# A change to a kernel

A Trainium2 kernel in Tile for eight cores. Each change is traced through the code before it is run; then its result is given, and at the end why.

## The inputs

From the reference program:

~~~python
kernel_name = 'mk_xattn_ffn_d1_seqx_r2_a7e938'
~~~

The reference program's inputs, by name, type and shape, before any split over the cores:

~~~text
x: bfloat16 [8, 1024, 512]
ctx_1024: bfloat16 [8, 64, 512]
L0_xattn_Wq: bfloat16 [512, 512]
L0_xattn_bq: bfloat16 [512]
L0_xattn_Wk: bfloat16 [512, 512]
L0_xattn_bk: bfloat16 [512]
L0_xattn_Wv: bfloat16 [512, 512]
L0_xattn_bv: bfloat16 [512]
L0_xattn_Wo: bfloat16 [512, 512]
L0_xattn_bo: bfloat16 [512]
L0_ffn_w_freq_real: bfloat16 [512, 512]
L0_ffn_w_freq_imag: bfloat16 [512, 512]
L0_ffn_bias: bfloat16 [512]
~~~

## The kernel

This version passes the check below.

~~~python
import re
import ml_dtypes
import numpy as np
from concourse import bass, mybir
from concourse.libnrt import ArmIdentity, get_fabric
BF = mybir.dt.bfloat16
F32 = mybir.dt.float32
ET = mybir.EngineType
AF = mybir.ActivationFunctionType
OP = mybir.AluOpType
D = 512
ISQ = 1.0 / float(np.sqrt(32.0))
WS = ("Wq", "Wk", "Wv", "Wo")
PE_COL = 1.0 / 1950
R_LO, R_HI = 1e-30, 1e20
XN_ENG = {"DVE": 0.33}
def input_shard_spec():
    return {"L0_xattn_" + k: (("core_a", "core_b"), "hbm") for k in WS}
def rank0_of(arm):
    base = arm.logical - arm.logical % 8
    for k in range(128):
        a = ArmIdentity(k, n=128)
        if a.logical == base:
            return a.pa
def dft_tables():
    n = np.arange(D)
    ang = 2.0 * np.pi * (np.outer(n, n) % D) / D
    c, s = np.cos(ang), np.sin(ang)
    c1, s1 = c.copy(), s.copy()
    c1[0], s1[0] = 0.0, 0.0
    f1 = np.zeros((8, 128, 4, 192))
    for r in range(8):
        rows = np.array([t * 128 + 16 * r + i for t in range(4) for i in range(16)])
        blk = np.concatenate([c1[:, rows], s1[:, rows], -c1[:, rows]], axis=1)
        f1[r] = blk.reshape(4, 128, 192).transpose(1, 0, 2)
    f2 = np.concatenate([c[:, 0:257], s[:, 1:256]], axis=1).reshape(4, 128, D).transpose(1, 0, 2) / D
    return f1.astype(ml_dtypes.bfloat16), f2.astype(ml_dtypes.bfloat16)
class Op:
    def __init__(self, name, engs, fn, deps=(), prio=0.0, ready=0.0, alloc=None, uses=()):
        self.name, self.engs, self.fn, self.prio, self.ready = name, engs, fn, prio, ready
        self.deps, self.alloc, self.uses = list(deps), alloc, list(uses)
PR = {"T": 5.56, "st": 2.11, "xT": -16.61, "q": 7.42, "s": 4.48, "av": 16.65, "aT": -45.39, "wo": -8.62,
      "x1": 14.55, "f": 7.25, "fT": 1.7, "guard": 63.79, "v": -16.25, "A": 2.54, "M": -8.6, "c1": 0.4,
      "c2": -9.75, "c3": 16.18, "c4": 16.29, "c5": 13.47, "f3": 3.11, "f4": 8.54, "f5": 22.02, "f6": -17.76,
      "a6": -1.06, "a7": 31.47, "bias": 0.43, "win": 0.03}
CHUNKS = [(0, 2), (2, 2), (4, 1), (5, 1), (6, 1), (7, 1)]
FIRST = {"warm": -20, "ctx": -8.4, "bq": -8.4, "k": -7}
def priority(name, p):
    m = re.match(r"(warm|ctx|bqe?|ke?|ve?|Ae?|Mall|Me?|guard|[wt]W[qkvo]|bW|tW|loads|st|rs|xn|xT|xb|qe|q|s|ex|"
                 r"av|nm|aT|wo|re|sb|rb|xc|x1T|fi|f)(\d*)e?\d?$", name)
    g, d = m.group(1), m.group(2)
    if g == "guard":
        return p["guard"]
    if g[1:] in WS or g == "tW" or g in ("bW", "loads"):
        return -10.0
    if g in ("warm", "ctx", "bq", "bqe", "k", "ke", "v", "ve", "A", "Ae", "M", "Me", "Mall"):
        k = {"bqe": "bq", "ke": "k", "ve": "v", "Ae": "A", "Me": "M", "Mall": "M"}.get(g, g)
        return FIRST.get(k, p.get(k)) + (0.1 * int(d) if g == "A" else 0.0)
    if g in ("st", "xn", "xT", "xb"):
        c = next(i for i, (j0, n) in enumerate(CHUNKS) if j0 <= int(d[0]) < j0 + n)
    elif g in ("rs", "q", "qe", "s", "ex"):
        c = int(d[0])
    if g in ("st", "xn", "xT", "rs", "q", "qe", "s", "ex", "xb"):
        base = CHUNKS[c][0] * p["T"] + p.get(f"c{c}", 0.0)
        if g in ("st", "rs", "xn"):
            return base + p["st"] + (-7 if c == 0 else 0) + (0.5 if g == "xn" else 0)
        if g == "xT":
            return base + p["xT"] + (-7 if c == 0 else 0)
        if g == "xb":
            return base + 8
        if g in ("q", "qe"):
            return base + p["q"] + int(d[1]) + (-7.6 if c == 0 else 0)
        return base + p["s"] + 0.5 * int(d[1])
    j = int(d[0])
    base = j * p["T"] + p.get(f"a{j}", 0.0)
    if g in ("f", "fi"):
        return j * p["fT"] + p["f"] + p.get(f"f{j}", 0.0)
    return base + p[{"nm": "av", "re": "wo", "sb": "x1", "rb": "x1", "xc": "x1", "x1T": "x1"}.get(g, g)] + \
        (0.5 if g == "xc" else 0.0)
def list_schedule(ops, bufs, p=PR, lat=0.2):
    window, users = p["win"], {}
    for o in ops:
        o.prio = priority(o.name, p)
        for k in o.uses:
            users.setdefault(k, []).append(o.name)
    free, done, on, owner, order = {}, {}, {}, {p: [] for p in bufs}, []
    left = list(ops)
    while left:
        cands = []
        for o in left:
            if not all(d in done for d in o.deps):
                continue
            t_res = 0.0
            if o.alloc:
                pool, key = o.alloc
                if len(owner[pool]) >= bufs[pool]:
                    old = users[owner[pool][-bufs[pool]]]
                    if any(u not in done for u in old):
                        continue
                    t_res = max(done[u] for u in old) + lat
            for e, cost in o.engs.items():
                t = max([free.get(e, 0.0), o.ready, t_res] + [done[d] + (lat if on[d] != e else 0.0) for d in o.deps])
                bias = p["bias"] if len(o.engs) > 1 and e == "DVE" else 0.0
                cands.append((t, t + cost, o.prio, t + cost + bias, o, e))
        assert cands, [o.name for o in left]
        best = {}
        for c in cands:
            o = c[4]
            if o.name not in best or c[3] < best[o.name][3]:
                best[o.name] = c
        cands = list(best.values())
        t0 = min(c[0] for c in cands)
        e0 = min((c for c in cands if c[0] == t0), key=lambda c: c[2])[5]
        t, end, _, _, o, e = min((c for c in cands if c[5] == e0 and c[0] <= t0 + window), key=lambda c: (c[2], c[0]))
        free[e], done[o.name], on[o.name] = end, end, e
        if o.alloc:
            owner[o.alloc[0]].append(o.alloc[1])
        order.append((o, e, t))
        left.remove(o)
    return order
def kernel(tc, ins, outs):
    nc = tc.nc
    out = outs[0]
    x = ins["x"]
    ctx = ins["ctx_1024"]
    fab = get_fabric()
    f1_np, f2_np = dft_tables()
    ident_d = nc.inline_tensor(np.eye(128).astype(ml_dtypes.bfloat16), name="ident_c")
    f1_d = nc.inline_tensor(f1_np.reshape(8, 128, 768), name="f1_c")
    f2_d = nc.inline_tensor(f2_np.reshape(128, 2048), name="f2_c")
    pid = nc.partition_id([ET.SP])
    with (
        tc.sbuf_pool(name="const", bufs=1) as cp,
        tc.sbuf_pool(name="work", bufs=4) as wp,
        tc.sbuf_pool(name="slow", bufs=1) as zp,
        tc.psum_pool(name="psm", bufs=5) as psm,
        tc.psum_pool(name="psw", bufs=1) as psw,
        tc.psum_pool(name="psa", bufs=1) as psa,
    ):
        ident = cp.tile([128, 128], BF, name="ident")
        wn = {k: cp.tile([128, 256], BF, name=f"n{k}") for k in WS}
        ws = {k: cp.tile([128, 2, 128], BF, name=f"s{k}") for k in WS}
        ctxn = cp.tile([64, D], BF, name="ctxn")
        xp = [cp.tile([128, 1, D], BF, name=f"x{j}") for j in range(2)]
        xp += [cp.tile([128, 2, D], BF, name=f"xp{c}") for c in range(1, 4)]
        xt = [xp[0][:, 0, :], xp[1][:, 0, :]] + [xp[2 + c][:, u, :] for c in range(3) for u in range(2)]
        wr = cp.tile([128, 4, D], BF, name="wr")
        wi = cp.tile([128, 4, D], BF, name="wi")
        f1 = cp.tile([128, 4, 192], BF, name="f1")
        f2 = cp.tile([128, 4, D], BF, name="f2")
        brow = {k: cp.tile([1, D], BF, name="b" + k) for k in ("bq", "bv")}
        bbc = {k: cp.tile([128, D], BF, name="b" + k) for k in ("bo", "fb")}
        def wload(eng, k):
            eng.dma_start(out=wn[k][:], in_=ins["L0_xattn_" + k][:, :])
        def xload(eng, i):
            n = 1 if i < 2 else 2
            j = i if i < 2 else 2 * (i - 1)
            eng.dma_start(out=xp[i][:], in_=x[bass.ds(pid, 1), j * 128:(j + n) * 128, :].rearrange("a (c p) i -> p (a c) i", p=128))
        def row(nm):
            return ins[nm][:].rearrange("(a n) -> a n", a=1)
        nc.scalar.dma_start(out=ident[:], in_=ident_d[:, :])
        wload(nc.scalar, "Wq")
        wload(nc.scalar, "Wk")
        wload(nc.gpsimd, "Wv")
        wload(nc.gpsimd, "Wo")
        for k in ("bq", "bv"):
            nc.gpsimd.dma_start(out=brow[k][:], in_=row("L0_xattn_" + k))
        xload(nc.sync, 0)
        xload(nc.sync, 1)
        nc.sync.dma_start(out=ctxn[:], in_=ctx[bass.ds(pid, 1), :, :].rearrange("a k d -> k (a d)"))
        xload(nc.sync, 2)
        def late_loads(e):
            def load(out, in_):
                d = nc.sync.dma_start(out=out, in_=in_)
                for k in WS:
                    tc.add_manual_dep(d.ins, evac[k].ins.name,
                                      mybir.DependencyInfo(mybir.DependencyClass.Sync, mybir.DependencyReason.DATA),
                                      reason="the weights go first")
            def fl(t, name):
                load(t[:], ins[name][:, :].rearrange("(c p) i -> p c i", p=128))
            def xl(i):
                j = 2 * (i - 1)
                load(xp[i][:], x[bass.ds(pid, 1), j * 128:(j + 2) * 128, :].rearrange("a (c p) i -> p (a c) i", p=128))
            load(f1[:].rearrange("p a b -> p (a b)"), f1_d[bass.ds(pid, 1), :, :].rearrange("a p f -> p (a f)"))
            fl(wr, "L0_ffn_w_freq_real")
            fl(wi, "L0_ffn_w_freq_imag")
            load(bbc["bo"][:], row("L0_xattn_bo").to_broadcast([128, D]))
            load(f2[:].rearrange("p a b -> p (a b)"), f2_d[:, :])
            xl(3)
            load(bbc["fb"][:], row("L0_ffn_bias").to_broadcast([128, D]))
            xl(4)
        nc.scalar.preload_act_table_set("natural_log_exp_and_others")
        eps = cp.tile([128, 1], F32, name="eps")
        nc.gpsimd.memset(eps[:], 1e-5)
        ones = cp.tile([1, 128], BF, name="ones")
        nc.gpsimd.memset(ones[:], 1.0)
        junk = cp.tile([128, D], BF, name="junk")
        warm = cp.tile([128, D], BF, name="warm")
        nc.vector.memset(warm[:], 0.0)
        kbd = cp.tile([128, 4, 2, 128], BF, name="kbd")
        nc.vector.memset(kbd[:], 0.0)
        vbd = cp.tile([128, 8, 66], BF, name="vbd")
        nc.vector.memset(vbd[:], 0.0)
        nc.vector.memset(vbd[0:64, :, 32:33], 1.0)
        nc.vector.memset(vbd[64:128, :, 65:66], 1.0)
        Mall = cp.tile([128, 4, D], BF, name="Mall")
        mine = cp.tile([64, D], BF, name="mine")
        stage = [cp.tile([128, D], BF, name=f"st{j}") for j in range(8)]
        land = cp.tile([128, 7, 8, D], BF, name="land")
        xb = [cp.tile([128, D], BF, name=f"xb{j}") for j in range(8)]
        wT = {k: cp.tile([128, 4, 2, 2, 128], BF, name="t" + k) for k in WS}
        ctxT = cp.tile([128, 4, 2, 64], BF, name="ctxT")
        bqc = cp.tile([128, 4], F32, name="bqc")
        AT = cp.tile([128, 4, 128], BF, name="AT")
        ps, sb, evac = {}, {}, {}
        ops = []
        def new(pool, key, shape, dt):
            if pool == "psa":
                ps[key] = psa.tile(shape, dt, name="psa_t")
                return ps[key]
            n = int(np.prod(shape[1:]))
            ap = psm.tile([128, D], F32, name="psm_t")[:]
            if dt == BF:
                ap = ap.bitcast(BF)
            ap = ap[0:shape[0], 0:n]
            if len(shape) == 3:
                ap = ap.rearrange("p (a b) -> p a b", a=shape[1])
            ps[key] = ap
            return ap
        def add(name, engs, cost, fn, deps=(), prio=0.0, ready=0.0, alloc=None, uses=()):
            if isinstance(engs, str):
                engs = {engs: cost}
            if alloc:
                alloc = (alloc, name)
                uses = [name] + list(uses)
            ops.append(Op(name, engs, fn, deps, prio, ready, alloc, uses))
        def move(e, o, i):
            return nc.vector.tensor_copy(o, i) if e == "DVE" else nc.scalar.copy(o, i)
        EVB = {"DVE": 0.34, "ACT": 0.48}
        def transpose_op(name, rows, dst, deps, prio, ready=0.0, cols=128):
            def pe(e):
                t = new("psm", name, [128, 4, cols], BF)
                for i, r in enumerate(rows()):
                    nc.tensor.transpose(t[:, i, :], r, ident[0:cols, 0:cols])
            add(name, "PE", cols * 4 * PE_COL, pe, deps, prio, ready, alloc="psm")
            add(name + "e", EVB, 0, lambda e: move(e, dst(), ps[name][:]), [name], prio, uses=[name])
        def warm_pe(e, n=6):
            t = psw.tile([128, D], F32, name="psw_t")
            for _ in range(n):
                nc.tensor.matmul(t[:], lhsT=warm[:, 0:128], rhs=warm[:], start=True, stop=True)
        add("warm0", "PE", 2.7, warm_pe, [], -20, 0.4)
        add("warm1", "PE", 1.0, lambda e: warm_pe(e, 4), ["wWo"], -20)
        add("warm2", "PE", 0.45, lambda e: warm_pe(e, 2), ["xT0"], -20)
        for w, k in enumerate(WS):
            def w_pe(e, k=k):
                t = new("psm", "w" + k, [128, 2, 128], BF)
                for i in range(2):
                    nc.tensor.transpose(t[:, i, :], wn[k][:, i * 128:(i + 1) * 128], ident[:])
            add("w" + k, "PE", 0.22, w_pe, [], ready=(3.1, 3.3, 3.8, 4.4)[w], alloc="psm")
            add("w" + k + "e", {"DVE": .22, "ACT": .33}, 0,
                lambda e, k=k: evac.__setitem__(k, move(e, ws[k][:], ps["w" + k])), ["w" + k], uses=["w" + k])
        def w_bcast(e):
            with tc.collective(replica_groups=[list(range(8))], shared_outs=[wT[k][:] for k in WS], sems=4) as cc:
                incs = [cc.remote_dma_broadcast_einops(wT[k][:].rearrange("p a b t o -> p (a b) (t o)"),
                                                       ws[k][:].rearrange("p t o -> p (t o)"), remote_sem=cc.sems[n],
                                                       repeat="R p f -> S p R f") for n, k in enumerate(WS)]
                for n, k in enumerate(WS):
                    cc.wait_inc(cc.sems[n], incs[n], acquire=[wT[k][:]])
        add("bW", "POOL", 0.2, w_bcast, ["w" + k + "e" for k in WS])
        for n, k in enumerate(WS):
            add("t" + k, "DMA", 1.45 if n else 1.2, lambda e: None, ["t" + WS[n - 1] if n else "bW"])
        add("loads", "SP", 0.0, late_loads, ["w" + k + "e" for k in WS])
        add("tW", "POOL", 0.1, lambda e: None, ["tWo"])
        def ctx_pe(e):
            t = new("psm", "ctx", [128, 4, 64], BF)
            for i in range(4):
                nc.tensor.transpose(t[:, i, :], ctxn[:, i * 128:(i + 1) * 128], ident[0:64, 0:64])
        add("ctx", "PE", 0.22, ctx_pe, [], -8.4, 4.8, alloc="psm")
        add("ctxe0", {"ACT": .28}, 0, lambda e: move(e, ctxT[:, :, 0, :], ps["ctx"][:]), ["ctx"], -9, uses=["ctx"])
        add("ctxe1", {"ACT": .28}, 0, lambda e: move(e, ctxT[:, :, 1, :], ps["ctx"][:]), ["ctx"], -9, uses=["ctx"])
        def bq_pe(e):
            t = new("psm", "bq", [128, 4], F32)
            for i in range(4):
                nc.tensor.matmul(t[:, i:i + 1], lhsT=brow["bq"][:, i * 128:(i + 1) * 128], rhs=ones[:, 0:1],
                                 start=True, stop=True)
        add("bq", "PE", 0.18, bq_pe, [], -8.4, 4.8, alloc="psm")
        add("bqe", "DVE", 0.1, lambda e: nc.vector.tensor_copy(bqc[:], ps["bq"][:]), ["bq"], -9, uses=["bq"])
        def k_pe(e):
            t = new("psm", "k", [128, 4, 64], F32)
            for o in range(4):
                for i in range(4):
                    nc.tensor.matmul(t[:, o, :], lhsT=wT["Wk"][:, o, i // 2, i % 2, :], rhs=ctxT[:, i, 0, :],
                                     start=(i == 0), stop=(i == 3))
        def k_evac(hs):
            def fn(e):
                for h in hs:
                    dst = kbd[32 * h:32 * h + 32, :, h // 2, (h % 2) * 64:(h % 2) * 64 + 64]
                    src = ps["k"][32 * h:32 * h + 32, :, :]
                    if e == "ACT":
                        nc.scalar.mul(dst, src, ISQ)
                    else:
                        nc.vector.tensor_scalar(dst, src, ISQ, None, OP.mult)
            return fn
        add("k", "PE", 0.6, k_pe, ["ctxe0"] + ["tWk"], -7, alloc="psm")
        add("ke0", "DVE", 0.7, k_evac((0, 2)), ["k"], -7, uses=["k"])
        add("ke1", "ACT", 0.75, k_evac((1, 3)), ["k"], -7, uses=["k"])
        def v_pe(e):
            t = new("psm", "v", [128, D], F32)
            for i in range(4):
                nc.tensor.matmul(t[:], lhsT=ctxT[:, i, :, :].rearrange("p a k -> p (a k)"), rhs=wT["Wv"][:, :, i // 2, i % 2, :],
                                 start=(i == 0), stop=False)
            nc.tensor.matmul(t[:], lhsT=ones[:], rhs=brow["bv"][:], start=False, stop=True)
        def v_src(h):
            return ps["v"][64 * h:64 * h + 64].rearrange("p (u a d) -> p u a d", u=8, a=2)[:, :, h, :]
        add("v", "PE", 2560 * PE_COL, v_pe, ["ctxe0", "ctxe1"] + ["tWv"], 5, alloc="psm")
        add("ve0", EVB, 0, lambda e: move(e, vbd[0:64, :, 0:32], v_src(0)), ["v"], 5, uses=["v"])
        add("ve1", EVB, 0, lambda e: move(e, vbd[64:128, :, 33:65], v_src(1)), ["v"], 5, uses=["v"])
        def spec1(k):
            def fn(e):
                if k == 0:
                    new("psm", "A0", [128, 4, 128], F32)
                for d in range(4):
                    nc.tensor.matmul(ps["A0"][:, k, :], lhsT=wr[:, d, k * 128:(k + 1) * 128], rhs=f1[:, d, 0:128],
                                     start=(d == 0), stop=False)
                for d in range(4):
                    nc.tensor.matmul(ps["A0"][:, k, :], lhsT=wi[:, d, k * 128:(k + 1) * 128], rhs=f1[:, d, 64:192],
                                     start=False, stop=(d == 3))
            return fn
        for k in range(4):
            add(f"A{k}", "PE", 1024 * PE_COL, spec1(k), [f"A{k - 1}"] if k else [], 6 + .1 * k, 15.1,
                alloc=None if k else "psm", uses=[] if not k else ["A0"])
        add("Ae", {"DVE": .6, "ACT": .48}, 0, lambda e: move(e, AT[:], ps["A0"][:]), ["A3"], 6, uses=["A0"])
        def spec2(e):
            t = new("psm", "M", [64, D], F32)
            for a, (lo, hi) in enumerate(((0, 257), (257, 512))):
                for k in range(4):
                    nc.tensor.matmul(t[:, lo:hi], lhsT=AT[:, k, a * 64:(a + 1) * 64], rhs=f2[:, k, lo:hi],
                                     start=(k == 0), stop=(k == 3))
        qs = cp.tile([64, 256], F32, name="qs")
        def spec_e(e):
            p = ps["M"]
            nc.vector.tensor_copy(qs[:, 0:255], p[:, 257:512])
            nc.vector.tensor_copy(mine[:, 0:257:256], p[:, 0:257:256])
            nc.vector.tensor_tensor(mine[:, 1:256], p[:, 1:256], qs[:, 0:255], OP.add)
            nc.vector.tensor_tensor(mine[:, 511:256:-1], p[:, 1:256], qs[:, 0:255], OP.subtract)
        def bcast(e):
            with tc.collective(replica_groups=[list(range(8))], shared_outs=[Mall[:]], sems=1) as cc:
                inc = cc.remote_dma_broadcast_einops(Mall[:], mine[:], remote_sem=cc.sems[0],
                                                     repeat="R (t i) c -> S (R i) t c",
                                                     sizes={"t": 4, "i": 16})
                cc.wait_inc(cc.sems[0], inc, acquire=[Mall[:]])
        add("M", "PE", 2048 * PE_COL, spec2, ["Ae"], 6, 16.9, alloc="psm")
        add("Me", "DVE", 1.12, spec_e, ["M"], 6, uses=["M"])
        add("Mall", "POOL", 3.2, bcast, ["Me"], 6)
        XREADY = (3.5, 4.3, 5.5, 5.5, 17.6, 17.6, 19.0, 19.0)
        T = 4.7
        CH = list(CHUNKS)
        chunk_of = {j0 + u: (c, u) for c, (j0, n) in enumerate(CH) for u in range(n)}
        def st1(e, c, u, j):
            st = wp.tile([128, 6], F32, name="st")
            nc.vector.bn_stats(st[:], xt[j])
            nc.vector.bn_aggr(sb["mv", c][:, u, :], st[:])
        def rs1(e, c, lo, hi):
            rs = sb["rs", c][:, lo:hi, :]
            nc.scalar.activation(rs, sb["mv", c][:, lo:hi, 1:2], AF.Ln, bias=eps[:])
            nc.scalar.activation(rs, rs, AF.Exp, scale=-0.5)
        def xn(e, c, u, j):
            sb["xn", j] = wp.tile([128, D], BF, name="xn")
            eng = nc.vector if e == "DVE" else nc.gpsimd
            eng.tensor_scalar(sb["xn", j][:], xt[j], sb["mv", c][:, u, 0:1], sb["rs", c][:, u, :],
                              OP.subtract, OP.mult)
        def xb_f(e, j):
            nc.gpsimd.tensor_tensor(xb[j][:], xt[j], bbc["bo"][:], OP.add)
        def q_pe(e, c, n, h):
            t = new("psm", f"q{c}{h}", [128, 2, n], F32)
            for a in range(2):
                o = 2 * h + a
                for i in range(4):
                    nc.tensor.matmul(t[:, a, :], lhsT=wT["Wq"][:, o, i // 2, i % 2, :],
                                     rhs=sb["xT", c][:, i, :], start=(i == 0), stop=(i == 3))
        def q_ev(e, c, n, h):
            t, d = ps[f"q{c}{h}"], sb["qT", c][:, 2 * h:2 * h + 2, :]
            if e == "DVE":
                nc.vector.tensor_tensor(d, t, bqc[:, 2 * h:2 * h + 2].unsqueeze(2).to_broadcast([128, 2, n]), OP.add)
            else:
                for a in range(2):
                    nc.scalar.activation(d[:, a, :], t[:, a, :], AF.Identity, bias=bqc[:, 2 * h + a:2 * h + a + 1])
        def s_pe(e, c, n, o, w):
            t = new("psm", f"s{c}{o}", [128, 2 * w, n], F32)
            for a in range(2 * w):
                nc.tensor.matmul(t[:, a, :], lhsT=kbd[:, o + a // 2, a % 2, :], rhs=sb["qT", c][:, o + a // 2, :],
                                 start=True, stop=True)
        def s_ex(e, c, o, w):
            nc.scalar.activation(sb["ex", c][:, 2 * o:2 * o + 2 * w, :], ps[f"s{c}{o}"], AF.Exp)
        for c, (j0, nt) in enumerate(CH):
            b, n = j0 * T, nt * 128
            bl, bq_ = (-7, -7.6) if c == 0 else (b, b)
            sb["mv", c] = cp.tile([128, nt, 2], F32, name=f"mv{c}")
            sb["rs", c] = cp.tile([128, nt, 1], F32, name=f"rs{c}")
            sb["xT", c] = cp.tile([128, 4, n], BF, name=f"xT{c}")
            sb["qT", c] = cp.tile([128, 4, n], BF, name=f"qT{c}")
            sb["ex", c] = cp.tile([128, 8, n], BF, name=f"ex{c}")
            for u in range(nt):
                j = j0 + u
                add(f"st{j}", "DVE", 0.8, lambda e, c=c, u=u, j=j: st1(e, c, u, j), ["xn1"] if j > 1 else [], bl - 3, XREADY[j])
                add(f"xn{j}", XN_ENG, 0, lambda e, c=c, u=u, j=j: xn(e, c, u, j), [f"rs{c}" + (str(u) if c == 0 else "")], bl - 2.5)
                add(f"xb{j}", "POOL", 1.35, lambda e, j=j: xb_f(e, j), [], b + 8, max(XREADY[j], 15.6))
                transpose_op(f"xT{j}",
                             lambda j=j: [sb["xn", j][:, i * 128:(i + 1) * 128] for i in range(4)],
                             lambda c=c, u=u: sb["xT", c][:, :, u * 128:u * 128 + 128], [f"xn{j}"], bl - 1.5)
            if c == 0:
                for u in range(2):
                    add(f"rs{c}{u}", "ACT", 0.43, lambda e, c=c, u=u: rs1(e, c, u, u + 1), [f"st{u}"])
            else:
                add(f"rs{c}", "ACT", 0.43, lambda e, c=c, nt=nt: rs1(e, c, 0, nt), [f"st{j0 + u}" for u in range(nt)])
            for h in range(2):
                add(f"q{c}{h}", "PE", 8 * n * PE_COL, lambda e, c=c, n=n, h=h: q_pe(e, c, n, h),
                    [f"xT{j0 + u}e" for u in range(nt)] + ["tWq"], bq_ + h, alloc="psm")
                add(f"qe{c}{h}", {"DVE": .06 + .27 * nt, "ACT": .4 + .16 * nt}, 0,
                    lambda e, c=c, n=n, h=h: q_ev(e, c, n, h), [f"q{c}{h}", "bqe"], bq_ + h, uses=[f"q{c}{h}"])
            w = 2 // nt
            for o in range(0, 4, w):
                add(f"s{c}{o}", "PE", 2 * w * n * PE_COL, lambda e, c=c, n=n, o=o, w=w: s_pe(e, c, n, o, w),
                    [f"qe{c}{o // 2}", "ke0", "ke1"], b + 1 + o * .5, alloc="psm")
                add(f"ex{c}{o}", "ACT", 0.48, lambda e, c=c, o=o, w=w: s_ex(e, c, o, w),
                    [f"s{c}{o}"], b + 1 + o * .5, uses=[f"s{c}{o}"])
        def av(e, j):
            t = new("psa", f"av{j}", [128, 2, 512], F32)
            c, o = chunk_of[j][0], chunk_of[j][1] * 128
            for u in range(8):
                nc.tensor.matmul(t[:, u // 4, (u % 4) * 66:(u % 4) * 66 + 66], lhsT=sb["ex", c][:, u, o:o + 128],
                                 rhs=vbd[:, u, :], start=True, stop=True)
        rcs = cp.tile([128, 8, 2, 8], F32, name="rcs")
        okl = cp.tile([128, 128], F32, name="okl")
        okh = cp.tile([128, 128], F32, name="okh")
        nok = cp.tile([128, 1], F32, name="nok")
        bad = cp.tile([128, 1], F32, name="bad")
        landb = cp.tile([128, 7], F32, name="landb")
        badb = cp.tile([128, 8], BF, name="badb")
        nc.gpsimd.memset(landb[:], 0.0)
        def norm(e, j):
            pv = ps[f"av{j}"][:, :, 0:264].rearrange("p a (h e) -> p a h e", e=33)
            rc = rcs[:, j, :, :].unsqueeze(3)
            nc.vector.reciprocal(rc, pv[:, :, :, 32:33])
            at = sb["at", j] = wp.tile([128, D], BF, name="at")
            nc.vector.tensor_tensor(at[:].rearrange("p (a h e) -> p a h e", a=2, h=8), pv[:, :, :, 0:32],
                                    rc.to_broadcast([128, 2, 8, 32]), OP.mult)
        def wo(e, j):
            t = new("psm", f"wo{j}", [128, D], F32)
            for i in range(4):
                nc.tensor.matmul(t[:], lhsT=sb["aT", j][:, i, :], rhs=wT["Wo"][:, :, i // 2, i % 2, :], start=(i == 0), stop=(i == 3))
        def resid(e, j):
            sb["x1", j] = wp.tile([128, D], BF, name="x1")
            sm = sb["sm", j] = wp.tile([128, 1], F32, name="sm")
            nc.vector.scalar_tensor_tensor(sb["x1", j][:], ps[f"wo{j}"][:], 1.0, xb[j][:], OP.mult, OP.add, accum_out=sm[:])
        def x1b(e, j):
            sb["x1b", j] = wp.tile([128, D], BF, name="x1b")
            nc.vector.tensor_tensor(sb["x1b", j][:], sb["x1", j][:], bbc["fb"][:], OP.add)
        def rs2(e, j):
            rs = sb["rs2", j] = wp.tile([128, 1], F32, name="rs2")
            em = wp.tile([128, 1], F32, name="em")
            sq = wp.tile([128, 1], F32, name="sq")
            nc.scalar.activation(em[:], sb["sm", j][:], AF.Square, scale=1.0 / D)
            nc.scalar.activation(em[:], em[:], AF.Identity, scale=-1.0, bias=eps[:])
            nc.scalar.activation(junk[:], sb["x1", j][:], AF.Square, accum_out=sq[:])
            nc.scalar.activation(rs[:], sq[:], AF.Ln, scale=1.0 / D, bias=em[:])
            nc.scalar.activation(rs[:], rs[:], AF.Exp, scale=-0.5)
        def tr_dst(nm, j):
            sb[nm, j] = wp.tile([128, 4, 128], BF, name=nm)
            return sb[nm, j][:]
        def parts(j):
            return [(0, 512)] if j < 6 else [(0, 256), (256, 512)]
        def ffn(e, j, lo, hi):
            t = new("psm", f"f{j}{lo}", [128, D], F32)
            for i in range(4):
                nc.tensor.matmul(t[:, lo:hi], lhsT=sb["x1T", j][:, i, :], rhs=Mall[:, i, lo:hi], start=(i == 0), stop=(i == 3))
        def final(e, j, lo, hi):
            nc.vector.scalar_tensor_tensor(stage[j][:, lo:hi], ps[f"f{j}{lo}"][:, lo:hi], sb["rs2", j][:],
                                           sb["x1b", j][:, lo:hi], OP.mult, OP.add)
        for j in range(8):
            b, c = j * T + 4, chunk_of[j][0]
            add(f"av{j}", "PE", 528 * PE_COL, lambda e, j=j: av(e, j), ["ve0", "ve1"] + [f"ex{c}{o}" for o in range(0, 4, 2 // CH[c][1])],
                b, alloc="psa")
            add(f"nm{j}", "DVE", 0.89, lambda e, j=j: norm(e, j), [f"av{j}"], b, uses=[f"av{j}"])
            transpose_op(f"aT{j}", lambda j=j: [sb["at", j][:, i * 128:(i + 1) * 128] for i in range(4)],
                         lambda j=j: tr_dst("aT", j), [f"nm{j}"], b + 1)
            add(f"wo{j}", "PE", 2048 * PE_COL, lambda e, j=j: wo(e, j), [f"aT{j}e"] + ["tWo"],
                b + 2, alloc="psm")
            add(f"re{j}", "DVE", 0.62, lambda e, j=j: resid(e, j), [f"wo{j}", f"xb{j}"], b + 2, uses=[f"wo{j}"])
            add(f"rb{j}", "ACT", 1.25, lambda e, j=j: rs2(e, j), [f"re{j}"], b + 3)
            add(f"xc{j}", "DVE", 0.34, lambda e, j=j: x1b(e, j), [f"re{j}"], b + 3.5)
            transpose_op(f"x1T{j}", lambda j=j: [sb["x1", j][:, i * 128:(i + 1) * 128] for i in range(4)],
                         lambda j=j: tr_dst("x1T", j), [f"re{j}"], b + 3)
            for lo, hi in parts(j):
                add(f"f{j}{lo}", "PE", 4 * (hi - lo) * PE_COL, lambda e, j=j, lo=lo, hi=hi: ffn(e, j, lo, hi),
                    [f"x1T{j}e", "Mall"], b + 4, alloc="psm")
                add(f"fi{j}{lo}", "DVE", 0.1 + 0.56 * (hi - lo) / 512, lambda e, j=j, lo=lo, hi=hi: final(e, j, lo, hi),
                    [f"f{j}{lo}", f"rb{j}", f"xc{j}"], b + 4, uses=[f"f{j}{lo}"])
        def guard(e):
            rv = rcs[:].rearrange("p j a h -> p (j a h)")
            nc.vector.tensor_scalar(okl[:], rv, R_LO, None, OP.is_ge)
            nc.vector.scalar_tensor_tensor(okh[:], rv, R_HI, okl[:], OP.is_le, OP.mult)
            nc.vector.tensor_reduce(nok[:], okh[:], mybir.AxisListType.X, OP.add)
            nc.vector.tensor_scalar(bad[:], nok[:], -1.0, 128.0, OP.mult, OP.add)
            nc.vector.tensor_copy(badb[:, 7:8], bad[:])
        add("guard", "DVE", 1.2, guard, ["nm7"], 7 * T + 7.2)
        order = list_schedule(ops, {"psm": 5, "psa": 1})
        with tc.manual_schedule(engines={ET.PE, ET.DVE, ET.Activation, ET.Pool}):
            for o, e, t in order:
                o.fn(e)
        ends = {o.name: t + o.engs[e] for o, e, t in order}
        pieces = sorted(((j, lo, hi) for j in range(8) for lo, hi in parts(j)), key=lambda q: ends[f"fi{q[0]}{q[1]}"])
        flag_at = sum(ends[f"fi{j}{lo}"] < ends["guard"] + 0.3 for j, lo, hi in pieces)
        with tc.collective(replica_groups=[list(range(8))], shared_outs=[land[:], landb[:]], sems=len(pieces) + 1) as cc:
            sems = cc.sems
            for arm in tc.SwitchCoreId(engines=[ET.Pool], n=128):
                r = arm.logical % 8
                d = rank0_of(arm)
                if r != 0:
                    m = fab.get_dma_mask(arm.pa.rid, int(arm.pa.se_id), d.rid, int(d.se_id))
                    for n, (j, lo, hi) in enumerate(pieces + [(None, 0, 0)]):
                        if n == flag_at:
                            cc.remote_dma(landb[:, r - 1:r], bad[:], remote_sem=sems[-1],
                                          pid=d.pnc, routing_id=d.rid, dma_engine_mask=m)
                        if j is None:
                            break
                        cc.remote_dma(land[:, r - 1, j, lo:hi], stage[j][:, lo:hi], remote_sem=sems[n],
                                      pid=d.pnc, routing_id=d.rid, dma_engine_mask=m)
                else:
                    cc.wait_entry_barrier(synchronizes=[land[:], landb[:]])
                    for n, (j, lo, hi) in enumerate(pieces + [(None, 0, 0)]):
                        if n == flag_at:
                            cc.wait_inc(sems[-1], 80, acquire=[landb[:]])
                        if j is None:
                            break
                        cc.wait_inc(sems[n], 80, acquire=[land[:, :, j, lo:hi]])
        for arm in tc.SwitchCoreId(engines=[ET.SP], n=128):
            if arm.logical % 8 == 0:
                for j, lo, hi in pieces:
                    nc.sync.dma_start(out=out[0, j * 128:(j + 1) * 128, lo:hi], in_=stage[j][:, lo:hi])
                    nc.sync.dma_start(out=out[1:8, j * 128:(j + 1) * 128, lo:hi].rearrange("b p d -> p b d"),
                                      in_=land[:, :, j, lo:hi])
        onec = cp.tile([128, 1], BF, name="onec")
        nc.gpsimd.memset(onec[:], 1.0)
        nc.vector.tensor_copy(badb[:, 0:7], landb[:])
        pf = psm.tile([128, D], F32, name="psm_t")
        nc.tensor.matmul(pf[0:1, 0:8], lhsT=onec[:], rhs=badb[:], start=True, stop=True)
        cnt = cp.tile([1, 1], F32, name="cnt")
        flag = cp.tile([1, 1], mybir.dt.int32, name="flag")
        nc.vector.tensor_reduce(cnt[:], pf[0:1, 0:8], mybir.AxisListType.X, OP.add)
        nc.vector.tensor_scalar(flag[:], cnt[:], 0.0, None, OP.is_gt)
        unsafe = nc.values_load(flag[0:1, 0:1], engines=[ET.SP, ET.PE, ET.DVE, ET.Activation, ET.Pool], min_val=0, max_val=1)
        with tc.If(unsafe > 0):
            with tc.For_i(0, 8, 1) as bi:
                nc.sync.dma_start(out=ctxn[:], in_=ctx[bass.ds(bi, 1), :, :].rearrange("a k d -> k (a d)"))
                ctx_pe("")
                for a in range(2):
                    nc.vector.tensor_copy(ctxT[:, :, a, :], ps["ctx"])
                k_pe("")
                k_evac((0, 1, 2, 3))("DVE")
                v_pe("")
                nc.vector.tensor_copy(vbd[0:64, :, 0:32], v_src(0))
                nc.vector.tensor_copy(vbd[64:128, :, 33:65], v_src(1))
                with tc.For_i(0, 1024, 128) as ti:
                    xz = xp[0][:, 0, :]
                    nc.sync.dma_start(out=xz, in_=x[bass.ds(bi, 1), bass.ds(ti, 128), :].rearrange("a p i -> p (a i)"))
                    xt[0] = xz
                    CH[0] = (0, 1)
                    for k in ("xT", "qT", "ex"):
                        sb[k, 0] = sb[k, 5]
                    st1("DVE", 0, 0, 0)
                    st1("DVE", 0, 1, 0)
                    rs1("ACT", 0, 0, 2)
                    xn("DVE", 0, 0, 0)
                    xb_f("POOL", 0)
                    def flip(dst, src):
                        t = new("psm", "flip", [128, 4, 128], BF)
                        for i in range(4):
                            nc.tensor.transpose(t[:, i, :], src[:, i * 128:(i + 1) * 128], ident[:])
                        nc.vector.tensor_copy(dst, t)
                    flip(sb["xT", 0][:], sb["xn", 0][:])
                    for h in range(2):
                        q_pe("", 0, 128, h)
                        q_ev("ACT", 0, 128, h)
                    sc = psa.tile([128, 2, 512], F32, name="psa_t")
                    for o in range(4):
                        nc.tensor.matmul(sc[:, o // 2, (o % 2) * 256:(o % 2) * 256 + 256], lhsT=sb["qT", 0][:, o, :],
                                         rhs=kbd[:, o, :, :].rearrange("p a k -> p (a k)"), start=True, stop=True)
                    mx = zp.tile([128, 16], F32, name="mx")
                    sh = wr[:].rearrange("p a b -> p (a b)").bitcast(F32).rearrange("p (h k) -> p h k", k=64)
                    pz = wi[:].rearrange("p a b -> p (a b)")[:, 0:1024]
                    sv = sc[:].rearrange("p a (h k) -> p (a h) k", k=64)
                    nc.vector.tensor_reduce(mx[:], sv, mybir.AxisListType.X, OP.max)
                    nc.vector.tensor_tensor(sh, sv, mx[:].unsqueeze(2).to_broadcast([128, 16, 64]), OP.subtract)
                    nc.scalar.activation(pz, sh.rearrange("p h k -> p (h k)"), AF.Exp)
                    for g in range(2):
                        flip(sb["ex", 0][:, 4 * g:4 * g + 4, :], pz[:, g * 512:(g + 1) * 512])
                    av("", 0)
                    norm("", 0)
                    sb["aT", 0] = wp.tile([128, 4, 128], BF, name="aT")
                    flip(sb["aT", 0][:], sb["at", 0][:])
                    wo("", 0)
                    resid("", 0)
                    rs2("", 0)
                    x1b("", 0)
                    sb["x1T", 0] = wp.tile([128, 4, 128], BF, name="x1T")
                    flip(sb["x1T", 0][:], sb["x1", 0][:])
                    ffn("", 0, 0, 512)
                    oz = stage[0] = xp[1][:, 0, :]
                    final("", 0, 0, 512)
                    nc.sync.dma_start(out=out[bass.ds(bi, 1), bass.ds(ti, 128), :].rearrange("a p i -> p (a i)"), in_=oz)
~~~

## The check

Each version is built for the chip and then run in the instruction-level simulator with its race detector on. The run must end, and the outputs must be finite and agree with the reference within bounds. A version can fail by a data race, a semaphore race, a deadlock, NaN or inf, wrong values, a read of memory that it has not written, or a refusal by the build. The simulator fills memory that was never written with NaN and refuses most reads of bytes that still belong to an earlier tile. Tile gives a tile its slot at its first write; tiles of one tag take their slots in the order in which the code first writes them, while other ready work may be reordered; a deadlock over slots is found when the kernel is built.

## Change 1, to the kernel above

~~~diff
--- before.py
+++ after.py
@@ -43,7 +43,7 @@
       "x1": 14.55, "f": 7.25, "fT": 1.7, "guard": 63.79, "v": -16.25, "A": 2.54, "M": -8.6, "c1": 0.4,
       "c2": -9.75, "c3": 16.18, "c4": 16.29, "c5": 13.47, "f3": 3.11, "f4": 8.54, "f5": 22.02, "f6": -17.76,
       "a6": -1.06, "a7": 31.47, "bias": 0.43, "win": 0.03}
-CHUNKS = [(0, 2), (2, 2), (4, 1), (5, 1), (6, 1), (7, 1)]
+CHUNKS = [(0, 1), (1, 1), (2, 2), (4, 1), (5, 1), (6, 1), (7, 1)]
 FIRST = {"warm": -20, "ctx": -8.4, "bq": -8.4, "k": -7}
 def priority(name, p):
     m = re.match(r"(warm|ctx|bqe?|ke?|ve?|Ae?|Mall|Me?|guard|[wt]W[qkvo]|bW|tW|loads|st|rs|xn|xT|xb|qe|q|s|ex|"
@@ -63,13 +63,13 @@
     if g in ("st", "xn", "xT", "rs", "q", "qe", "s", "ex", "xb"):
         base = CHUNKS[c][0] * p["T"] + p.get(f"c{c}", 0.0)
         if g in ("st", "rs", "xn"):
-            return base + p["st"] + (-7 if c == 0 else 0) + (0.5 if g == "xn" else 0)
+            return base + p["st"] + (-7 if c < 2 else 0) + (0.5 if g == "xn" else 0)
         if g == "xT":
-            return base + p["xT"] + (-7 if c == 0 else 0)
+            return base + p["xT"] + (-7 if c < 2 else 0)
         if g == "xb":
             return base + 8
         if g in ("q", "qe"):
-            return base + p["q"] + int(d[1]) + (-7.6 if c == 0 else 0)
+            return base + p["q"] + int(d[1]) + (-7.6 if c < 2 else 0)
         return base + p["s"] + 0.5 * int(d[1])
     j = int(d[0])
     base = j * p["T"] + p.get(f"a{j}", 0.0)
@@ -168,7 +168,6 @@
         xload(nc.sync, 0)
         xload(nc.sync, 1)
         nc.sync.dma_start(out=ctxn[:], in_=ctx[bass.ds(pid, 1), :, :].rearrange("a k d -> k (a d)"))
-        xload(nc.sync, 2)
         def late_loads(e):
             def load(out, in_):
                 d = nc.sync.dma_start(out=out, in_=in_)
@@ -181,6 +180,7 @@
             def xl(i):
                 j = 2 * (i - 1)
                 load(xp[i][:], x[bass.ds(pid, 1), j * 128:(j + 2) * 128, :].rearrange("a (c p) i -> p (a c) i", p=128))
+            xl(2)
             load(f1[:].rearrange("p a b -> p (a b)"), f1_d[bass.ds(pid, 1), :, :].rearrange("a p f -> p (a f)"))
             fl(wr, "L0_ffn_w_freq_real")
             fl(wi, "L0_ffn_w_freq_imag")
@@ -250,7 +250,7 @@
                 nc.tensor.matmul(t[:], lhsT=warm[:, 0:128], rhs=warm[:], start=True, stop=True)
         add("warm0", "PE", 2.7, warm_pe, [], -20, 0.4)
         add("warm1", "PE", 1.0, lambda e: warm_pe(e, 4), ["wWo"], -20)
-        add("warm2", "PE", 0.45, lambda e: warm_pe(e, 2), ["xT0"], -20)
+        add("warm2", "PE", 0.45, lambda e: warm_pe(e, 2), ["wWo"], -20)
         for w, k in enumerate(WS):
             def w_pe(e, k=k):
                 t = new("psm", "w" + k, [128, 2, 128], BF)
@@ -352,7 +352,7 @@
         add("M", "PE", 2048 * PE_COL, spec2, ["Ae"], 6, 16.9, alloc="psm")
         add("Me", "DVE", 1.12, spec_e, ["M"], 6, uses=["M"])
         add("Mall", "POOL", 3.2, bcast, ["Me"], 6)
-        XREADY = (3.5, 4.3, 5.5, 5.5, 17.6, 17.6, 19.0, 19.0)
+        XREADY = (3.5, 4.1, 11.2, 11.2, 17.6, 17.6, 19.0, 19.0)
         T = 4.7
         CH = list(CHUNKS)
         chunk_of = {j0 + u: (c, u) for c, (j0, n) in enumerate(CH) for u in range(n)}
@@ -402,17 +402,13 @@
             sb["ex", c] = cp.tile([128, 8, n], BF, name=f"ex{c}")
             for u in range(nt):
                 j = j0 + u
-                add(f"st{j}", "DVE", 0.8, lambda e, c=c, u=u, j=j: st1(e, c, u, j), ["xn1"] if j > 1 else [], bl - 3, XREADY[j])
-                add(f"xn{j}", XN_ENG, 0, lambda e, c=c, u=u, j=j: xn(e, c, u, j), [f"rs{c}" + (str(u) if c == 0 else "")], bl - 2.5)
+                add(f"st{j}", "DVE", 0.8, lambda e, c=c, u=u, j=j: st1(e, c, u, j), ["xn0"] if j == 1 else ["xn1"] if j > 1 else [], bl - 3, XREADY[j])
+                add(f"xn{j}", XN_ENG, 0, lambda e, c=c, u=u, j=j: xn(e, c, u, j), [f"rs{c}"], bl - 2.5)
                 add(f"xb{j}", "POOL", 1.35, lambda e, j=j: xb_f(e, j), [], b + 8, max(XREADY[j], 15.6))
                 transpose_op(f"xT{j}",
                              lambda j=j: [sb["xn", j][:, i * 128:(i + 1) * 128] for i in range(4)],
                              lambda c=c, u=u: sb["xT", c][:, :, u * 128:u * 128 + 128], [f"xn{j}"], bl - 1.5)
-            if c == 0:
-                for u in range(2):
-                    add(f"rs{c}{u}", "ACT", 0.43, lambda e, c=c, u=u: rs1(e, c, u, u + 1), [f"st{u}"])
-            else:
-                add(f"rs{c}", "ACT", 0.43, lambda e, c=c, nt=nt: rs1(e, c, 0, nt), [f"st{j0 + u}" for u in range(nt)])
+            add(f"rs{c}", "ACT", 0.43, lambda e, c=c, nt=nt: rs1(e, c, 0, nt), [f"st{j0 + u}" for u in range(nt)])
             for h in range(2):
                 add(f"q{c}{h}", "PE", 8 * n * PE_COL, lambda e, c=c, n=n, h=h: q_pe(e, c, n, h),
                     [f"xT{j0 + u}e" for u in range(nt)] + ["tWq"], bq_ + h, alloc="psm")
@@ -503,7 +499,7 @@
             nc.vector.tensor_reduce(nok[:], okh[:], mybir.AxisListType.X, OP.add)
             nc.vector.tensor_scalar(bad[:], nok[:], -1.0, 128.0, OP.mult, OP.add)
             nc.vector.tensor_copy(badb[:, 7:8], bad[:])
-        add("guard", "DVE", 1.2, guard, ["nm7"], 7 * T + 7.2)
+        add("guard", "DVE", 1.2, guard, [f"nm{j}" for j in range(8)], 7 * T + 7.2)
         order = list_schedule(ops, {"psm": 5, "psa": 1})
         with tc.manual_schedule(engines={ET.PE, ET.DVE, ET.Activation, ET.Pool}):
             for o, e, t in order:
@@ -567,10 +563,9 @@
                     xt[0] = xz
                     CH[0] = (0, 1)
                     for k in ("xT", "qT", "ex"):
-                        sb[k, 0] = sb[k, 5]
+                        sb[k, 0] = sb[k, 6]
                     st1("DVE", 0, 0, 0)
-                    st1("DVE", 0, 1, 0)
-                    rs1("ACT", 0, 0, 2)
+                    rs1("ACT", 0, 0, 1)
                     xn("DVE", 0, 0, 0)
                     xb_f("POOL", 0)
                     def flip(dst, src):
~~~

### Trace

1. The hunks in order.
- `CHUNKS`: seven chunks; tile j maps to chunk 0,1,2,2,3,4,5,6. Shapes of `mv`, `rs`, `xT`, `qT`, `ex` and op names change.
- `priority`: offsets now for `c < 2`.
- `xload(nc.sync, 2)` removed; `xl(2)` placed first in `late_loads`: tile `xp[2]`, hence `xt[2]`, `xt[3]`.
- `warm2` depends on `wWo`: pool `psw`.
- `XREADY`: model times.
- `st1` depends on `xn0`; `xn{j}` depends on `rs{c}`; one `rs{c}` per chunk.
- `guard` depends on all `nm{j}`: `rcs`.
- Fallback: `sb[k, 6]`, one `st1`, `rs1(..., 0, 1)`.

2. Names and priorities. Does `priority` parse every new name? `rs0`..`rs6` give `c = int(d[0])` in 0..6, within `CHUNKS`. `q01`: digits "01", c = 0, `d[1]` = 1. `qe61`: the alternation tries `qe` first, digits "61". With nt = 1, `w = 2 // nt` = 2, so o takes 0 and 2: `s00`, `s02`, `ex62`. For c = 2, w = 1 and o = 0..3. `c6` is absent from `PR` and `p.get(f"c{c}", 0.0)` returns 0. `av{j}` depends on `ex{c}{o}` for `range(0, 4, 2 // CH[c][1])`: j = 0 gives `ex00`, `ex02`; j = 3 gives `ex20`..`ex23`; j = 7 gives `ex60`, `ex62`. All exist.

3. Shapes for chunk 0 and 1, n = 128. `q_pe` takes `[128, 2, 128]` fp32, 256 of 512 columns. `s_pe` takes `[128, 4, 128]` fp32, 512 columns, one bank; each matmul has `start=True, stop=True`, so the cleared bits affect no open sum. a = 3, o = 2 reads `kbd[:, 3, 1, :]` and `qT[:, 3, :]`, in range. `s_ex` writes `ex[:, 0:4]` and `ex[:, 4:8]`, covering all 8. `av` for j = 1 gets `chunk_of[1]` = (1, 0), offset 0. `xT{j}e` writes `[:, :, 0:128]` of a tile 128 wide. `st1` for j = 1 writes `mv1[:, 0, :]`, and `rs1(e, 1, 0, 1)` reads `mv1[:, 0:1, 1:2]`. Space: `xT`, `qT`, `ex` still total 8 tiles of tokens; the only growth is padding on two small tiles.

4. The moved load. Who writes `xp[2]` before its first read? Previously the DMA was traced before everything. Now it is traced when `o.fn(e)` of op `loads` runs in `for o, e, t in order`. The readers are `st2`, `st3`, `xn2`, `xn3`, `xb2`, `xb3`. None lists `loads` in `deps`: `st2` has only `["xn1"]` and `ready` 11.2. Dependency tracking follows traced order, so correctness needs `loads` placed in `order` before `st2`. The address: `xl(2)` gives `j = 2 * (2 - 1)` = 2, rows 256:512, the same rows as the removed `xload`, where n = 2 and j = 2.

5. Place of `loads` in `order`. Its deps are `w{k}e` for four weights. `wWq`, `wWk`, `wWv`, `wWo` are ready at 3.1, 3.3, 3.8, 4.4, priority -10. `warm0` holds PE from 0.4 to 3.1. `wWq` runs 3.1–3.32, `wWk` to about 3.54, `wWv` 3.8–4.02, `wWo` from 4.4 unless `xT0` (ready after `xn0`) takes PE briefly. `st0` runs on DVE 3.5–4.3, `rs0` on ACT 4.5–4.93, `xn0` 5.13–5.46, so `xT0` cannot start before 5.66, and `wWo` runs 4.4–4.62. Its evacuation starts after 4.8 on DVE or ACT and finishes near 5.0–5.3. `loads` on "SP" becomes a candidate at about 5.3–5.5. The scheduler always takes the engine of the smallest start `t0` and an op within 0.03 of it, so `loads` is emitted long before any op with start 11.2. `xb2` has ready `max(11.2, 15.6)`. The load is traced before every reader, and Tile places the read-after-write wait on the DMA.

6. Can the manual dependency of `xl(2)` close a cycle? `load` makes the DMA wait on each `evac[k]`. The evacuations wait on `w{k}` transposes, which wait on the weight DMAs and `psm` slots; none needs `xp[2]`. `evac[k]` is filled before `late_loads` runs, since `loads` depends on those ops. On the SP queue `xl(2)` sits after `xload` 0, 1 and `ctxn`, which have no waits, and before the later loads, which wait on the same evacuations. On DVE, the evacuation is emitted ahead of `st2` by step 5, so `st2` blocking DVE cannot hold it back.

7. `warm2`. It now follows `wWo`, beside `warm1`. Each call makes a new `psw_t` tile in a one-slot pool; the tile is only written by PE matmuls, which complete in program order per the Trainium skill page "TensorE: Matmul & The Clock Gate". The operand `warm` was set by `memset`. No reader exists to race.

8. Slots under the new order. `psm` (5) and `psa` (1) are modelled: an allocating op waits until all `uses` of the tile `bufs` back are scheduled, so emission order frees each slot before reuse. The `wp` tags with 4 slots (`st`, `xn`, `at`, `aT`, `x1`, `sm`, `em`, `sq`, `x1b`, `rs2`, `x1T`) are not modelled. Here a deadlock needs a fifth tile of a tag written before the first one's last reader is emitted, in a way that blocks that reader. `st` is read at once by `bn_aggr`. `xn0` is read by `xT0` near 5.7; `xn4` cannot come before 17.6. For `x1b`, `rs2`, `x1T`: `f{j}` waits on `Mall`, which follows `M` (16.9–17.95), `Me` (to about 19.3) and 3.2 on POOL, about 22.7. Tile 4 starts at 17.6: `st4` 18.4, `rs3` 19.0, `xn4` 19.6, `xT4e` about 20.5, q and evacuation about 21.6, scores and exp about 22.9, `av4` and `nm4` about 24.5, `re4` near 27. So `re4`, the fifth `x1`, comes well after `f0` and `fi0` can start near 23. `fi0` has priority 7.25 against `re4` at 22.24 − 8.62 = 13.6, so DVE prefers it. For later tiles `f{j}` follows its own chain directly; `f5` at priority 37.8 may lag, but only tiles 4–7 remain, which is four slots, provided `fi1`..`fi3` (priorities 9–15.5) are emitted before `re5`..`re7`, which the times support. The exact order is not computed by hand; a slot deadlock is possible but not shown.

9. `guard` reads all of `rcs` (128 values). With every `nm{j}` as a dependency each `rcs[:, j]` is written before the read; shifted priorities cannot let it run after `nm7` alone. `flag_at` counts pieces in 0..10; sender and receiver use the same loop, `sems` stays 11, the constant 80 is untouched.

10. Fallback branch, built even if not taken. `sb[k, 6]` is tile 7's chunk, n = 128, matching `q_pe("", 0, 128, h)`. `mv0` is now `[128, 1, 2]`; the removed `st1("DVE", 0, 1, 0)` would have indexed u = 1 out of range, and `rs1("ACT", 0, 0, 1)` fits `rs0` of `[128, 1, 1]`. `chunk_of[0]` = (0, 0) gives offset 0 in `av`. `xn` reads `rs[:, 0, :]`, written just before.

11. Forecast. No fault is certain. The riskiest new access is `st2` reading `xp[2]` with no listed dependency on `loads`; it is closed by `XREADY = (3.5, 4.1, 11.2, 11.2, ...)`, which places it after `loads` near 5.4. The remaining risk is a slot deadlock in the unmodelled `wp` tags, which step 8 finds unlikely. The version should pass.

Verdict before the run: it passes the check (chance of passing: 85 in 100).

### Result

The version passed the check.

## Why change 1 passed

A near version read memory that it had not written, or went out of bounds:

~~~text
concourse.bass_interp.WorkerFailure: Worker process crashed during simulation: 1 (exit code 1), 2 (exit code 1), 3 (exit code 1), 4 (exit code 1), 5 (exit code 1), 6 (exit code 1), 7 (exit code 1), 8 (exit code 1)
Worker 1 raised RuntimeError: Attempt to read data for sbuf tensor rcs_224 (id: 97) accessed memory that's partially uninitialized
(The other workers' errors are in this exception's `raised`, and on stderr.)
~~~

From that version to this one:

~~~diff
--- before.py
+++ after.py
@@ -500,5 +500,5 @@
             nc.vector.tensor_scalar(bad[:], nok[:], -1.0, 128.0, OP.mult, OP.add)
             nc.vector.tensor_copy(badb[:, 7:8], bad[:])
-        add("guard", "DVE", 1.2, guard, ["nm7"], 7 * T + 7.2)
+        add("guard", "DVE", 1.2, guard, [f"nm{j}" for j in range(8)], 7 * T + 7.2)
         order = list_schedule(ops, {"psm": 5, "psa": 1})
         with tc.manual_schedule(engines={ET.PE, ET.DVE, ET.Activation, ET.Pool}):
~~~

The weakest place is `guard`, which reads all of `rcs`, `[128, 8, 2, 8]`, through `rv` (8·2·8 = 128 values per partition), while each `norm` writes only `rcs[:, j, :, :]`. The rule comes from the code: ops are traced in the order `list_schedule` returns, that order follows `deps`, `ready` times, priorities and the modelled `psm` and `psa` slots, of which only `deps` ties `guard` to a writer of `rcs`, and Tile makes a read wait only on writes traced before it. The line `add("guard", "DVE", 1.2, guard, [f"nm{j}" for j in range(8)], ...)` traces the read after all eight writers.

The near version kept `["nm7"]` and stopped with `rcs_224` "partially uninitialized": some `nm{j}` was traced after `guard`. The message does not name it; `nm6` is likely. Tile 7's `c` offset is now the absent `c6`, 0 instead of 13.47, while tile 6's fell only from 16.29 (`c4`) to 13.47 (`c5`), so tile 7's early ops now have the smaller priority number and are preferred: bases 6·5.56 + 13.47 = 46.83 against 7·5.56 = 38.92. In the original kernel the bases were 49.65 and 52.39, so tile 7 likely came last and `["nm7"]` sufficed by priority alone.

Another exposed read, `st2` on `xp[2]`, is held behind `loads` by `XREADY` 11.2 in a deterministic build-time order. No run on a chip is shown.

The trace in hindsight. Step 9 decided it: with every `nm{j}` listed, all of `rcs` is written before `guard` reads it; the near version confirms that this line was needed, though step 11 ranked `xp[2]` riskier.

Step 8 is false at "`M` (16.9–17.95), `Me` (to about 19.3) and 3.2 on POOL, about 22.7": `M` depends on `Ae`, which follows `A0`..`A3` (ready 15.1, 0.525 each, ending no earlier than 17.2), so `Ae` ends no earlier than 17.88, `M` 19.13, `Me` 20.45 and `Mall` 23.85, and `f0` cannot start before about 24.05, not near 23. Its slot count for tiles 4–7 holds, and its priorities 8.95–15.46 recount correctly. In step 5, `rs0` starts at 4.55, not 4.5, because the evacuation of `wWv` holds ACT until then; and `xT0` starts near 6.1, after `warm1` and `warm2`, not near 5.7 as step 8 says. Neither shift changes a conclusion. Step 8 rested on estimated times, not a computed order; the pass settles that no `wp` slot deadlock arises.

To carry over. When chunking or priorities of a build-time list scheduler change, check that an op reading a whole buffer has every op that writes a slice of it in `deps`, directly or through a chain of `deps`. A dependency on the highest-numbered writer alone holds only while every other writer is also scheduled before the reader.
